# A change to a kernel

A Trainium2 kernel in Tile for eight cores. Each change is traced through the code before it is run; then its result is given, and at the end why.

## The inputs

From the reference program:

~~~python
kernel_name = 'mk_adj_ffn_d1_adj_r2_beff75'
_drawn_inputs = setup_float32
def setup_float32(seed: int=0):
    np.random.seed(seed)
    _w = jnp.asarray
    def _rec_inputs():
        import jax
        import jax.numpy as jnp
        _gk = jax.random.key(0)
        x = -0.0002928 + 1 * jax.random.normal(jax.random.fold_in(_gk, 1), (4096, 256), jnp.float32)
        _a = jax.random.bernoulli(jax.random.fold_in(_gk, 2), 0.000488281, (4096, 4096))
        _a = jnp.logical_or(_a, jnp.swapaxes(_a, -1, -2))
        _a = jnp.logical_or(_a, jnp.eye(4096, dtype=bool))
        _af = _a.astype(jnp.float32)
        _af = _af * jax.random.uniform(jax.random.fold_in(_gk, 3), (4096, 4096), jnp.float32, 0.05, 5.41998)
        adj = _af
        return (x, adj)
    x, adj = _rec_inputs()
    def _L0_gnn_setup():
        import jax, jax.numpy as jnp
        import numpy as np
        N = 4096
        D = 256
        EPS = 1e-12
        key = jax.random.key(0)
        k1, k2 = jax.random.split(key)
        cur = jax.random.normal(k1, (N, D), dtype=jnp.float32)
        incidence_m = jax.random.normal(k2, (N, N), dtype=jnp.float32)
        return {'cur': cur, 'incidence_m': incidence_m}
    _L0_gnn_all = _L0_gnn_setup()
    _L0_gnn_in = {k: v for k, v in _L0_gnn_all.items() if k in ()}
    del _L0_gnn_all
    def _L0_ffn_setup():
        import jax, jax.numpy as jnp
        import numpy as np
        MAX_THRESHOLD = 0.25
        B, S, D, E = (8, 2048, 256, 8)
        key = jax.random.key(0)
        ks = jax.random.split(key, 5)
        scale = 1.0 / np.sqrt(D)
        return {'inputs': jax.random.normal(ks[0], (B, S, D), dtype=jnp.float32), 'W_gate': jax.random.normal(ks[1], (D, E), dtype=jnp.float32) * scale, 'b_gate': jnp.zeros((E,), dtype=jnp.float32), 'W_thr': jax.random.normal(ks[2], (D, 1), dtype=jnp.float32) * scale, 'b_thr': jnp.zeros((1,), dtype=jnp.float32), 'W_exp': jax.random.normal(ks[3], (E, D, D), dtype=jnp.float32) * scale, 'b_exp': jnp.zeros((E, D), dtype=jnp.float32)}
    _L0_ffn_all = _L0_ffn_setup()
    _L0_ffn_in = {k: v for k, v in _L0_ffn_all.items() if k in ('W_gate', 'b_gate', 'W_thr', 'b_thr', 'W_exp', 'b_exp')}
    del _L0_ffn_all
    return {'x': x, 'adj': adj, 'L0_ffn_W_gate': _L0_ffn_in['W_gate'], 'L0_ffn_b_gate': _L0_ffn_in['b_gate'], 'L0_ffn_W_thr': _L0_ffn_in['W_thr'], 'L0_ffn_b_thr': _L0_ffn_in['b_thr'], 'L0_ffn_W_exp': _L0_ffn_in['W_exp'], 'L0_ffn_b_exp': _L0_ffn_in['b_exp']}
def setup_float32(seed=0):
    import zlib
    import numpy as np
    out = dict(_drawn_inputs(seed))
    spreads = {'L0_ffn_b_gate': (0.0, 0.1), 'L0_ffn_b_exp': (0.0, 0.1)}
    factors = {}
    for name, (base, spread) in spreads.items():
        noise = np.random.default_rng([zlib.crc32(name.encode()), seed]).standard_normal(out[name].shape)
        drawn = base * np.exp(spread * noise) if base else spread * noise
        out[name] = jnp.asarray(drawn.astype(out[name].dtype))
    for name, factor in factors.items():
        out[name] = (out[name] * factor).astype(out[name].dtype)
    return out
def setup_inputs():
    return {k: jnp.asarray(v).astype(jnp.bfloat16) for k, v in setup_float32(0).items()}
~~~

## The kernel

This version passes the check below.

~~~python
from concourse import bass, mybir
from concourse.masks import make_identity
BF = mybir.dt.bfloat16
F32 = mybir.dt.float32
A = mybir.AluOpType
AF = mybir.ActivationFunctionType
AX = mybir.AxisListType
ET = mybir.EngineType
GROUP = [list(range(8))]
P, N, D, E = 128, 4096, 256, 8
T = 4
NB = N // P
YW = 258
H = N // 2
def input_shard_spec():
    rows = (("core_a", "core_b", "hbm"), None)
    return {"x": rows, "adj": rows}
class Net:
    def __init__(self, tc, ins, outs, pools):
        self.tc, self.nc, self.ins, self.out = tc, tc.nc, ins, outs[0]
        self.cp, self.ap, self.mp, self.tp, self.wp, self.pp, self.pa, self.pm = pools
        self.adjs, self.mks, self.hs, self.ats, self.accs = {}, {}, {}, {}, {}
        self.x1s, self.zs, self.zts, self.exs, self.gs, self.us, self.rws, self.oms = {}, {}, {}, {}, {}, {}, {}, {}
    def alloc_adj(self):
        self.adjs = {k: [self.ap.tile([P, H], BF, name=f"adj{k}_{h}") for h in range(2)] for k in range(T)}
    def load_adj(self, k, h):
        self.nc.sync.dma_start(out=self.adjs[k][h][:], in_=self.ins["adj"][k * P:(k + 1) * P, h * H:(h + 1) * H])
    def load_weights(self, eng):
        cp, ins = self.cp, self.ins
        self.wg = cp.tile([P, 2, E + 1], BF, name="wg")
        eng.dma_start(out=self.wg[:, :, 0:E], in_=ins["L0_ffn_W_gate"].rearrange("(k p) e -> p k e", p=P))
        eng.dma_start(out=self.wg[:, :, E:E + 1], in_=ins["L0_ffn_W_thr"].rearrange("(k p) e -> p k e", p=P))
        self.bg = cp.tile([1, E + 1], BF, name="bg")
        eng.dma_start(out=self.bg[:, 0:E], in_=ins["L0_ffn_b_gate"].rearrange("(o e) -> o e", o=1))
        eng.dma_start(out=self.bg[:, E:E + 1], in_=ins["L0_ffn_b_thr"].rearrange("(o e) -> o e", o=1))
        self.be = cp.tile([1, E * D], BF, name="be")
        eng.dma_start(out=self.be[:], in_=ins["L0_ffn_b_exp"].rearrange("(o e) f -> o (e f)", o=1))
        self.wx = cp.tile([P, 2, E, D], BF, name="wx")
        for k in range(2):
            eng.dma_start(out=self.wx[:, k], in_=ins["L0_ffn_W_exp"][:, k * P:(k + 1) * P, :].rearrange("e p f -> p e f"))
    def consts(self):
        nc, cp = self.nc, self.cp
        self.ident = cp.tile([P, P], BF, name="ident")
        make_identity(nc, self.ident[:])
        self.ones = cp.tile([1, P], BF, name="ones")
        nc.vector.memset(self.ones[:], 1.0)
        self.mhalf = cp.tile([P, 2], F32, name="mhalf")
        nc.vector.memset(self.mhalf[:], -0.5)
        self.warm = cp.tile([P, 1], F32, name="warm")
        nc.vector.memset(self.warm[:], 0.0)
        nc.scalar.activation(self.warm[:], self.warm[:], AF.Exp)
        self.ym = cp.tile([P, T, YW], BF, name="ym")
        nc.vector.memset(self.ym[:, :, D:YW], 1.0)
    def norm_x(self, xs):
        nc, cp = self.nc, self.cp
        self.xs = xs
        st = cp.tile([P, T, 6], F32, name="st")
        mv = cp.tile([P, T, 2], F32, name="mv")
        rs = [cp.tile([P, 2], F32, name=f"rs{i}") for i in range(2)]
        for i in range(2):
            for t in (2 * i, 2 * i + 1):
                nc.vector.bn_stats(st[:, t], xs[:, t])
                nc.vector.bn_aggr(mv[:, t], st[:, t])
            ve = cp.tile([P, 2], F32, name=f"ve{i}")
            nc.vector.tensor_scalar(ve[:], mv[:, 2 * i:2 * i + 2, 1], 1e-5, None, A.add)
            nc.gpsimd.tensor_tensor(rs[i][:], ve[:], self.mhalf[:], A.pow)
        for t in range(T):
            nc.vector.tensor_scalar(self.ym[:, t, 0:D], xs[:, t], mv[:, t, 0:1], rs[t // 2][:, t % 2:t % 2 + 1], A.subtract, A.mult)
    def count(self, k):
        nc, wp = self.nc, self.wp
        cs = wp.tile([P, 2], F32, name="cs")
        mk = []
        for h in range(2):
            m = self.mp.tile([P, H], BF, name=f"mk{h}")
            nc.vector.tensor_scalar(m[:], self.adjs[k][h][:], 0.0, 0.0, A.is_gt, A.add, accum_out=cs[:, h:h + 1])
            mk.append(m)
        cc = wp.tile([P, 1], F32, name="cc")
        nc.gpsimd.tensor_scalar(cc[:], cs[:, 0:1], cs[:, 1:2], 1e-24, A.add, A.max)
        hh = wp.tile([P, 1], F32, name="hh")
        nc.gpsimd.tensor_tensor(hh[:], cc[:], self.mhalf[:, 0:1], A.pow)
        self.mks[k], self.hs[k] = mk, hh
    def diag(self, k):
        dg = self.wp.tile([P, P], BF, name="dg")
        self.nc.vector.tensor_scalar(dg[:], self.ident[:], self.hs[k][:], None, A.mult)
        self.hs[k] = dg
    def inc(self, k, h):
        nc = self.nc
        m, a = self.mks[k][h], self.adjs[k][h]
        nc.vector.tensor_scalar(m[:], a[:], 0.0, self.hs[k][:], A.is_gt, A.mult)
        nc.vector.tensor_tensor(a[:], a[:], m[:], A.add)
    def flip_add(self, k, gs):
        nc = self.nc
        at = self.ats.setdefault(k, {})
        for g in gs:
            pt = self.pp.tile([P, 4, P], F32, name="pt", tag="pp")
            for j in range(4):
                b = g * 4 + j
                c = slice((b % 16) * P, (b % 16 + 1) * P)
                nc.tensor.matmul(pt[:, j], lhsT=self.adjs[k][b // 16][:, c], rhs=self.ident[:], start=True, stop=False)
                nc.tensor.matmul(pt[:, j], lhsT=self.mks[k][b // 16][:, c], rhs=self.hs[k][:], start=False, stop=True)
            o = self.tp.tile([P, 4, P], BF, name=f"at{g}")
            nc.scalar.copy(o[:], pt[:])
            at[g] = o
    def flip(self, k, qs):
        nc = self.nc
        at = self.ats.setdefault(k, {})
        for q in qs:
            pt = self.pp.tile([P, 8, P], BF, name="ptb", tag="pp")
            for j in range(8):
                b = q * 8 + j
                c = slice((b % 16) * P, (b % 16 + 1) * P)
                nc.tensor.transpose(pt[:, j], self.adjs[k][b // 16][:, c], self.ident[:])
            for s in range(2):
                o = self.tp.tile([P, 4, P], BF, name=f"at{2 * q + s}")
                at[2 * q + s] = o
                nc.scalar.copy(o[:], pt[:, 4 * s:4 * s + 4])
    def main(self, k, bs):
        nc = self.nc
        if 0 in bs:
            self.accs[k] = self.pa.tile([P, D + 1], F32, name="acc")
        acc = self.accs[k]
        for b in bs:
            nc.tensor.matmul(acc[:], lhsT=self.ats[k][b // 4][:, b % 4], rhs=self.ya[:, b // T, b % T, 0:D + 1], start=b == 0, stop=b == NB - 1)
    def resid(self, k):
        nc, wp = self.nc, self.wp
        acc = self.accs[k]
        rd = wp.tile([P, 1], F32, name="rd")
        nc.vector.reciprocal(rd[:], acc[:, D:D + 1])
        x1 = wp.tile([P, D], F32, name="x1")
        nc.vector.scalar_tensor_tensor(x1[:], acc[:, 0:D], rd[:], self.xs[:, k], A.mult, A.add)
        s2 = wp.tile([P, 6], F32, name="s2")
        m2 = wp.tile([P, 2], F32, name="m2")
        r2 = wp.tile([P, 1], F32, name="r2")
        nc.vector.bn_stats(s2[:], x1[:])
        nc.vector.bn_aggr(m2[:], s2[:])
        v2 = wp.tile([P, 1], F32, name="v2")
        nc.vector.tensor_scalar(v2[:], m2[:, 1:2], 1e-5, None, A.add)
        nc.gpsimd.tensor_tensor(r2[:], v2[:], self.mhalf[:, 0:1], A.pow)
        z = wp.tile([P, D], BF, name="z")
        nc.vector.tensor_scalar(z[:], x1[:], m2[:, 0:1], r2[:], A.subtract, A.mult)
        self.x1s[k], self.zs[k] = x1, z
    def zflip(self, k):
        nc = self.nc
        pz = self.pm.tile([P, 2, P], BF, name="pz", tag="pm")
        for c in range(2):
            nc.tensor.transpose(pz[:, c], self.zs[k][:, c * P:(c + 1) * P], self.ident[:])
        zt = self.wp.tile([P, 2, P], BF, name="zt")
        nc.scalar.copy(zt[:], pz[:])
        self.zts[k] = zt
    def gate(self, k):
        nc = self.nc
        zt = self.zts[k]
        pg = self.pm.tile([P, E + 1], F32, name="pg", tag="pm")
        nc.tensor.matmul(pg[:], lhsT=self.ones[:], rhs=self.bg[:], start=True, stop=False)
        for c in range(2):
            nc.tensor.matmul(pg[:], lhsT=zt[:, c], rhs=self.wg[:, c], start=False, stop=c == 1)
        self.gs[k] = pg
    def experts(self, k, qs):
        nc = self.nc
        zt = self.zts[k]
        ex = self.exs.setdefault(k, {})
        for q in qs:
            o = self.pp.tile([P, 2, D], F32, name="ex", tag="pp")
            of = o[:].rearrange("p e f -> p (e f)")
            nc.tensor.matmul(of, lhsT=self.ones[:], rhs=self.be[:, q * 512:(q + 1) * 512], start=True, stop=False)
            for c in range(2):
                nc.tensor.matmul(of, lhsT=zt[:, c], rhs=self.wx[:, c, 2 * q:2 * q + 2].rearrange("p e f -> p (e f)"), start=False, stop=c == 1)
            ex[q] = o
    def softmax(self, k):
        nc, wp = self.nc, self.wp
        pg = self.gs[k]
        nm = wp.tile([P, 1], F32, name="nm")
        nc.vector.tensor_reduce(nm[:], pg[:, 0:E], axis=AX.X, op=A.max, negate=True)
        th = wp.tile([P, 1], F32, name="th")
        nc.scalar.activation(th[:], pg[:, E:E + 1], AF.Tanh, scale=0.5)
        ep = wp.tile([P, E], F32, name="ep")
        sm = wp.tile([P, 1], F32, name="sm")
        nc.scalar.activation(ep[:], pg[:, 0:E], AF.Exp, bias=nm[:], accum_out=sm[:])
        t2 = wp.tile([P, 1], F32, name="t2")
        nc.vector.tensor_scalar(t2[:], th[:], 1.0, 0.125, A.add, A.mult)
        t3 = wp.tile([P, 1], F32, name="t3")
        nc.vector.tensor_scalar(t3[:], t2[:], sm[:], None, A.mult)
        u = wp.tile([P, E], F32, name="u")
        nc.vector.tensor_scalar(u[:], ep[:], t3[:], 0.0, A.subtract, A.max)
        ws = wp.tile([P, 1], F32, name="ws")
        nc.vector.reduce_sum(ws[:], u[:], axis=AX.X)
        w1 = wp.tile([P, 1], F32, name="w1")
        nc.vector.scalar_tensor_tensor(w1[:], ws[:], 0.0, ws[:], A.is_equal, A.add)
        rw = wp.tile([P, 1], F32, name="rw")
        nc.vector.reciprocal(rw[:], w1[:])
        un = wp.tile([P, E], F32, name="un")
        nc.vector.tensor_scalar(un[:], u[:], rw[:], None, A.mult)
        self.us[k] = un
    def combine(self, k):
        nc, wp = self.nc, self.wp
        om = wp.tile([P, D], BF, name="om")
        prev = self.x1s[k]
        for e in range(E):
            nx = om if e == E - 1 else wp.tile([P, D], F32, name="cmb")
            nc.vector.scalar_tensor_tensor(nx[:], self.exs[k][e // 2][:, e % 2], self.us[k][:, e:e + 1], prev[:], A.mult, A.add)
            prev = nx
        self.oms[k] = om
def kernel(tc, ins, outs):
    nc = tc.nc
    pool = lambda n, b, **kw: tc.tile_pool(name=n, bufs=b, **kw)
    PS = dict(space=bass.MemoryType.PSUM)
    with (
        pool("const", 1) as cp, pool("adjp", 1) as ap, pool("mkp", 2) as mp, pool("tp", 2) as tp, pool("work", 3) as wp,
        pool("pp", 5, **PS) as pp, pool("pa", 2, **PS) as pa, pool("pm", 1, **PS) as pm,
        nc.allow_non_contiguous_dma(reason="small weights"),
        tc.manual_schedule(),
    ):
        n = Net(tc, ins, outs, (cp, ap, mp, tp, wp, pp, pa, pm))
        xs = cp.tile([P, T, D], BF, name="xs")
        n.ya = ya = cp.tile([P, 8, T, YW], BF, name="ya")
        oa = [cp.tile([P, 8, D], BF, name=f"oa{k}") for k in range(T)]
        nc.sync.dma_start(out=xs[:], in_=ins["x"][:, :].rearrange("(t p) d -> p t d", p=P))
        with tc.collective(replica_groups=GROUP, shared_outs=[ya[:]], sems=1) as cc:
            n.alloc_adj()
            n.load_adj(0, 0)
            n.load_adj(0, 1)
            n.load_adj(1, 0)
            n.consts()
            n.norm_x(xs)
            inc = cc.remote_dma_broadcast_einops(ya[:].rearrange("p r t w -> p r (t w)"), n.ym[:].rearrange("p t w -> p (t w)"), remote_sem=cc.sems[0], repeat="R p f -> S p R f")
            cc.wait_inc(cc.sems[0], inc, acquire=[ya[:]])
        nc.vector.memset(n.adjs[1][1][:, 0:1], 0.0)
        n.load_adj(1, 1)
        n.load_adj(2, 0)
        n.load_adj(2, 1)
        n.load_weights(nc.sync)
        n.load_adj(3, 0)
        n.load_adj(3, 1)
        allb = range(NB)
        n.count(0)
        n.diag(0)
        n.flip_add(0, range(8))
        n.count(1)
        n.diag(1)
        n.flip_add(1, range(8))
        n.count(2)
        n.inc(2, 0)
        n.inc(2, 1)
        n.main(0, allb)
        n.resid(0)
        n.flip(2, range(4))
        n.zflip(0)
        n.gate(0)
        n.count(3)
        n.softmax(0)
        n.main(1, allb)
        n.experts(0, range(4))
        with tc.collective(replica_groups=GROUP, shared_outs=[o[:] for o in oa], sems=T) as co:
            def send(k):
                i = co.remote_dma_broadcast_einops(oa[k][:], n.oms[k][:], remote_sem=co.sems[k], repeat="R p f -> S p R f")
                co.wait_inc(co.sems[k], i, acquire=[oa[k][:]])
                nc.sync.dma_start(out=outs[0][:, :].rearrange("(r t p) d -> t p r d", t=T, p=P)[k], in_=oa[k][:])
            n.combine(0)
            send(0)
            n.resid(1)
            n.inc(3, 0)
            n.inc(3, 1)
            n.zflip(1)
            n.gate(1)
            n.main(2, range(0, 16))
            n.softmax(1)
            n.flip(3, range(4))
            n.main(2, range(16, 32))
            n.experts(1, range(4))
            n.combine(1)
            send(1)
            n.resid(2)
            n.main(3, range(0, 16))
            n.zflip(2)
            n.gate(2)
            n.softmax(2)
            n.main(3, range(16, 32))
            n.resid(3)
            n.experts(2, range(4))
            n.combine(2)
            send(2)
            n.zflip(3)
            n.gate(3)
            n.experts(3, range(4))
            n.softmax(3)
            n.combine(3)
            send(3)
~~~

## The check

Each version is built for the chip and then run in the instruction-level simulator with its race detector on. The run must end, and the outputs must be finite and agree with the reference within bounds. A version can fail by a data race, a semaphore race, a deadlock, NaN or inf, wrong values, a read of memory that it has not written, or a refusal by the build. The simulator fills memory that was never written with NaN and refuses most reads of bytes that still belong to an earlier tile. Tile gives a tile its slot at its first write; tiles of one tag take their slots in the order in which the code first writes them, while other ready work may be reordered; a deadlock over slots is found when the kernel is built. The race detector takes semaphore waits and drains, with what follows from them, as order. Queue order serves between TensorE's matmuls and transposes, except in the row-tile case below; on another engine it does not order a compute instruction's write after an earlier compute instruction's read, whatever the distance. It also counts as data races, when nothing orders them, two engines on one PSUM bank and 32-partition quadrant, reads included; two matmuls from different row tiles of one tiling mode into one bank and quadrant; and two Pool instructions in which different Q7 cores both read or both write the same 16 partitions, the cores being counted from each operand's start partition. A wait on an engine's compute instruction covers its earlier compute instructions. Most reads of SBUF or PSUM bytes last written under another tensor's name are refused, padding included.

## Change 1, to the kernel above

~~~diff
--- before.py
+++ after.py
@@ -12,6 +12,7 @@
 NB = N // P
 YW = 258
 H = N // 2
+SPLIT = 4
 def input_shard_spec():
     rows = (("core_a", "core_b", "hbm"), None)
     return {"x": rows, "adj": rows}
@@ -21,6 +22,7 @@
         self.cp, self.ap, self.mp, self.tp, self.wp, self.pp, self.pa, self.pm = pools
         self.adjs, self.mks, self.hs, self.ats, self.accs = {}, {}, {}, {}, {}
         self.x1s, self.zs, self.zts, self.exs, self.gs, self.us, self.rws, self.oms = {}, {}, {}, {}, {}, {}, {}, {}
+        self.prs, self.prevs = {}, {}
     def alloc_adj(self):
         self.adjs = {k: [self.ap.tile([P, H], BF, name=f"adj{k}_{h}") for h in range(2)] for k in range(T)}
     def load_adj(self, k, h):
@@ -33,8 +35,8 @@
         self.bg = cp.tile([1, E + 1], BF, name="bg")
         eng.dma_start(out=self.bg[:, 0:E], in_=ins["L0_ffn_b_gate"].rearrange("(o e) -> o e", o=1))
         eng.dma_start(out=self.bg[:, E:E + 1], in_=ins["L0_ffn_b_thr"].rearrange("(o e) -> o e", o=1))
-        self.be = cp.tile([1, E * D], BF, name="be")
-        eng.dma_start(out=self.be[:], in_=ins["L0_ffn_b_exp"].rearrange("(o e) f -> o (e f)", o=1))
+        self.be = cp.tile([E, D], BF, name="be")
+        eng.dma_start(out=self.be[:], in_=ins["L0_ffn_b_exp"][:, :])
         self.wx = cp.tile([P, 2, E, D], BF, name="wx")
         for k in range(2):
             eng.dma_start(out=self.wx[:, k], in_=ins["L0_ffn_W_exp"][:, k * P:(k + 1) * P, :].rearrange("e p f -> p e f"))
@@ -162,9 +164,8 @@
         for q in qs:
             o = self.pp.tile([P, 2, D], F32, name="ex", tag="pp")
             of = o[:].rearrange("p e f -> p (e f)")
-            nc.tensor.matmul(of, lhsT=self.ones[:], rhs=self.be[:, q * 512:(q + 1) * 512], start=True, stop=False)
             for c in range(2):
-                nc.tensor.matmul(of, lhsT=zt[:, c], rhs=self.wx[:, c, 2 * q:2 * q + 2].rearrange("p e f -> p (e f)"), start=False, stop=c == 1)
+                nc.tensor.matmul(of, lhsT=zt[:, c], rhs=self.wx[:, c, 2 * q:2 * q + 2].rearrange("p e f -> p (e f)"), start=c == 0, stop=c == 1)
             ex[q] = o
     def softmax(self, k):
         nc, wp = self.nc, self.wp
@@ -191,14 +192,36 @@
         un = wp.tile([P, E], F32, name="un")
         nc.vector.tensor_scalar(un[:], u[:], rw[:], None, A.mult)
         self.us[k] = un
-    def combine(self, k):
-        nc, wp = self.nc, self.wp
-        om = wp.tile([P, D], BF, name="om")
+    def products(self, k):
+        nc, wp = self.nc, self.wp
+        un, ex = self.us[k], self.exs[k]
+        ub = wp.tile([P, E], BF, name="ub")
+        nc.vector.tensor_copy(ub[:], un[:])
+        pu = self.pm.tile([E, P], BF, name="pu", tag="pm")
+        nc.tensor.transpose(pu[:], ub[:], self.ident[:])
+        ut = wp.tile([E, P], BF, name="ut")
+        nc.scalar.copy(ut[:], pu[:])
+        pr = wp.tile([P, E - SPLIT, D], BF, name="pr")
+        for e in range(SPLIT, E):
+            nc.scalar.activation(pr[:, e - SPLIT], ex[e // 2][:, e % 2], AF.Copy, scale=un[:, e:e + 1])
+        self.prs[k] = pr, ut
+    def chain(self, k):
+        nc, wp = self.nc, self.wp
         prev = self.x1s[k]
-        for e in range(E):
-            nx = om if e == E - 1 else wp.tile([P, D], F32, name="cmb")
+        for e in range(SPLIT):
+            nx = wp.tile([P, D], F32, name="cmb")
             nc.vector.scalar_tensor_tensor(nx[:], self.exs[k][e // 2][:, e % 2], self.us[k][:, e:e + 1], prev[:], A.mult, A.add)
             prev = nx
+        self.prevs[k] = prev
+    def total(self, k):
+        nc, wp = self.nc, self.wp
+        pr, ut = self.prs[k]
+        ps = self.pm.tile([P, D], F32, name="ps", tag="pm")
+        nc.tensor.matmul(ps[:], lhsT=ut[:], rhs=self.be[:], start=True, stop=False)
+        for e in range(E - SPLIT):
+            nc.tensor.matmul(ps[:], lhsT=self.ident[:], rhs=pr[:, e], start=False, stop=e == E - SPLIT - 1)
+        om = wp.tile([P, D], BF, name="om")
+        nc.vector.tensor_tensor(om[:], ps[:], self.prevs[k][:], A.add)
         self.oms[k] = om
 def kernel(tc, ins, outs):
     nc = tc.nc
@@ -220,12 +243,12 @@
             n.load_adj(0, 0)
             n.load_adj(0, 1)
             n.load_adj(1, 0)
+            n.load_adj(1, 1)
             n.consts()
             n.norm_x(xs)
             inc = cc.remote_dma_broadcast_einops(ya[:].rearrange("p r t w -> p r (t w)"), n.ym[:].rearrange("p t w -> p (t w)"), remote_sem=cc.sems[0], repeat="R p f -> S p R f")
             cc.wait_inc(cc.sems[0], inc, acquire=[ya[:]])
-        nc.vector.memset(n.adjs[1][1][:, 0:1], 0.0)
-        n.load_adj(1, 1)
+        nc.vector.memset(n.adjs[2][0][:, 0:1], 0.0)
         n.load_adj(2, 0)
         n.load_adj(2, 1)
         n.load_weights(nc.sync)
@@ -238,50 +261,60 @@
         n.count(1)
         n.diag(1)
         n.flip_add(1, range(8))
+        n.main(0, allb)
         n.count(2)
         n.inc(2, 0)
         n.inc(2, 1)
-        n.main(0, allb)
         n.resid(0)
-        n.flip(2, range(4))
+        n.main(1, range(0, 16))
         n.zflip(0)
         n.gate(0)
+        n.main(1, range(16, 32))
+        n.softmax(0)
+        n.flip(2, range(4))
+        n.experts(0, range(4))
         n.count(3)
-        n.softmax(0)
-        n.main(1, allb)
-        n.experts(0, range(4))
+        n.resid(1)
+        n.products(0)
+        n.chain(0)
+        n.main(2, range(0, 16))
+        n.total(0)
+        n.zflip(1)
+        n.gate(1)
+        n.inc(3, 0)
+        n.inc(3, 1)
+        n.main(2, range(16, 32))
+        n.softmax(1)
         with tc.collective(replica_groups=GROUP, shared_outs=[o[:] for o in oa], sems=T) as co:
             def send(k):
                 i = co.remote_dma_broadcast_einops(oa[k][:], n.oms[k][:], remote_sem=co.sems[k], repeat="R p f -> S p R f")
                 co.wait_inc(co.sems[k], i, acquire=[oa[k][:]])
                 nc.sync.dma_start(out=outs[0][:, :].rearrange("(r t p) d -> t p r d", t=T, p=P)[k], in_=oa[k][:])
-            n.combine(0)
             send(0)
-            n.resid(1)
-            n.inc(3, 0)
-            n.inc(3, 1)
-            n.zflip(1)
-            n.gate(1)
-            n.main(2, range(0, 16))
-            n.softmax(1)
             n.flip(3, range(4))
-            n.main(2, range(16, 32))
             n.experts(1, range(4))
-            n.combine(1)
-            send(1)
+            n.products(1)
+            n.chain(1)
             n.resid(2)
             n.main(3, range(0, 16))
+            n.total(1)
+            send(1)
             n.zflip(2)
             n.gate(2)
             n.softmax(2)
             n.main(3, range(16, 32))
+            n.experts(2, range(4))
             n.resid(3)
-            n.experts(2, range(4))
-            n.combine(2)
-            send(2)
+            n.products(2)
+            n.chain(2)
             n.zflip(3)
             n.gate(3)
-            n.experts(3, range(4))
+            n.experts(3, range(2))
+            n.total(2)
+            n.experts(3, range(2, 4))
+            send(2)
             n.softmax(3)
-            n.combine(3)
+            n.products(3)
+            n.chain(3)
+            n.total(3)
             send(3)
~~~

### Trace

1. The hunks, in the diff's order.
- `SPLIT = 4`, dicts `prs` and `prevs`.
- `be` changes from [1, 2048] to [8, 256], loaded by one plain DMA.
- `experts` loses the `ones`×`be` matmul; `start=c == 0` now opens each group (tag "pp", 5 banks).
- `combine` is replaced by `products` (tiles `ub`, `ut`, `pr`, PSUM `pu` tag "pm"), `chain` (`cmb`, e 0 to 3) and `total` (PSUM `ps` tag "pm", `om`).
- `load_adj(1, 1)` moves into the first collective, and the gating memset moves to `adjs[2][0][:, 0:1]`.
- The main order changes: `main(0)` is earlier, `main(1)` is split, and stage 0's combination comes before the second collective. At the end `zflip(3)`, `gate(3)`, `experts(3, range(2))`, `total(2)`, `experts(3, range(2, 4))`, `send(2)`, `softmax(3)`.

2. `be`: does the value survive? The old sum was x1 + Σ un_e·(z·W_e + b_e). The new bias part is `lhsT=ut[:]` [8, 128] against `rhs=self.be[:]` [8, 256], giving Σ_e un[p, e]·b_e[f]. The source `L0_ffn_b_exp` is [8, 256], so the shapes match, and both operands start at partition 0. The four products for e = 4..7 are added through the identity, and e = 0..3 through `chain`, starting from x1. Each term occurs once. The roundings of `ub` and `pr` to bf16 are of the same order as that of the bf16 output. The formula closes.

3. `experts`: trip c = 0 has start true, c = 1 has stop true. The output `of` is 512 fp32, one bank. The Trainium skill's PSUM page says a `first_mm` matmul clears the whole bank over the quadrants written; each `ex` tile has one group covering its bank, so no other open group is harmed. `wx` is written by the weight DMAs before `experts(0)`. Closed.

4. `products`: the transpose takes `ub` [128, 8] and writes `pu` [8, 128] in bf16, matching its input dtype. The count of 128 is even and contiguous from the bank start, so every pair is an aligned word. ScalarE copies `pu` to `ut`, all eight partitions. The activation reads `ex[2]` for e = 4, 5 and `ex[3]` for e = 6, 7, with `scale=un[:, e:e + 1]` a per-partition fp32 pointer, as the engine accepts. `pr[:, 0..3]` are all written before `total` reads them.

5. Does ScalarE share a bank with VectorE there? `chain` reads e = 0, 1 from `ex[0]` and e = 2, 3 from `ex[1]`. Those are different "pp" tiles, hence different banks from `ex[2]` and `ex[3]`. `range(SPLIT)` and `range(SPLIT, E)` close this.

6. `total`: the K = 8 matmul opens `ps`, then e = 0, 1, 2, 3 add, the last with stop true. Could K = 8 and K = 128 collide as row tiles? Both start at row 0, and the check counts different row tiles of one tiling mode; this is not such a pair. `tensor_tensor(om[:], ps[:], prev)` has one PSUM input and one SBUF input, which is legal.

7. The moved load: `adjs[1][1]` is now written by a DMA inside the first collective, before `count(1)`. The memset writes `adjs[2][0]` column 0, then `load_adj(2, 0)` overwrites the whole tile; the write-after-write is tracked on one tile. `count(2)` comes later. Closed.

8. Rotating SBUF tiles. `at{g}` has two slots: k = 2 needs k = 0, finished by `main(0, allb)`; k = 3 needs k = 1, finished by `main(1, range(16, 32))`. `mk` for k = 2 needs `flip_add(0)`, for k = 3 `flip_add(1)`, both earlier. `cmb` has three slots and four writes a chain: write 4 reuses write 1, already read by write 2. The last `cmb` of chain 2 is read in `total(2)`, before `chain(3)`. `x1` holds k = 2 and 3 at `chain(2)`, within three.

9. `acc` has two banks: k = 2 needs `resid(0)`, k = 3 needs `resid(1)`, both earlier. "pp" has five banks: `flip(3)` follows `products(0)` and `chain(0)`, which read all four `ex` tiles of k = 0. `experts(3, range(2))` needs one free bank and `ex[0]` of k = 2; `chain(2)` is earlier. No cycle.

10. Tag "pm" has one slot, `pool("pm", 1, **PS)`. Its tiles, in code order, each with its last reader:
- `pz`0 (copy in `zflip(0)`), `pg`0 (`softmax(0)`), `pu`0 (copy in `products(0)`), `ps`0 (add in `total(0)`), `pz`1, `pg`1 (`softmax(1)`), `pu`1, `ps`1, `pz`2, `pg`2 (`softmax(2)`), `pu`2. At each of these the reader stands before the next tile's first write.
- `pz`3 (copy in `zflip(3)`), then `pg`3, written in `gate(3)`. Its readers are `tensor_reduce(nm[:], pg[:, 0:E], ...)`, the Tanh and the Exp, all in `softmax(3)`.
- `ps`2 is the next "pm" tile, first written in `total(2)`. `softmax(3)` stands after `total(2)` and `send(2)`.

11. Is the last pair a cycle? The first matmul of `ps`2 needs the slot of `pg`3, hence VectorE's `tensor_reduce` and ScalarE's two activations. In program order VectorE has `tensor_tensor(om[:], ps[:], ...)` of `total(2)` before that `tensor_reduce`, and that add waits for `ps`2. So TensorE waits for VectorE's reduce, the reduce stands behind the add, and the add waits for TensorE. If the engines keep the written order, the cycle is closed.

12. Could the softmax be moved ahead? Its data needs only `pg`3; `nm`, `th`, `ep` and `sm` have free slots. A scheduler free to reorder would run it first and free the bank. The kernel stands under `tc.manual_schedule()`, whose body is not printed. Its name and the hand-interleaved halves of `main` point to the written order being kept. That point stays open.

13. `send(2)` and the remaining semaphores: `co.sems[k]` still has one broadcast and one wait per k; `om`0 is made before the collective opens and read inside it. Nothing new in the semaphores. SBUF growth is small: `pr` adds 6 KiB over three slots while `be` shrinks.

14. Weighing: values, banks, operands and the other pools close. The single fault is the one "pm" bank, held by `pg`3 across `total(2)`. With the written order kept, it is a certain slot deadlock, met when the kernel is built, before anything runs; only a reordering of `softmax(3)` would save the version. The forecast is a deadlock.

Verdict before the run: it deadlocks (chance of passing: 27 in 100).

### Result

The version deadlocked.

~~~text
concourse.bass_interp.DeadlockException: Deadlock detected!
Tile ps_934 (needed by I-935, InstMatmult from kernel.py::220) is waiting for a slot of tag 'pm' of pool 'pm' (bufs=1); all of that tag's slots are held by pg_924.
If the tiles on a line above must be live at the same time, raise bufs= for their tag or give some of them another tag.
Core 0, ins I-936, InstMatmult from kernel.py::222 deadlocked waiting for instruction I-935, InstMatmult from kernel.py::220 to start in instruction I-936
Core 0, ins I-937, InstMatmult from kernel.py::222 deadlocked waiting for instruction I-936, InstMatmult from kernel.py::222 to start in instruction I-937
Core 0, ins I-938, InstMatmult from kernel.py::222 deadlocked waiting for instruction I-937, InstMatmult from kernel.py::222 to start in instruction I-938
Core 0, ins I-941, InstTensorTensor from kernel.py::224 deadlocked waiting for instruction I-939, InstMatmult from kernel.py::222 to complete in instruction I-941
Core 0, ins I-943, InstMatmult from kernel.py::168 deadlocked waiting for instruction I-939, InstMatmult from kernel.py::222 to start in instruction I-943
Core 0, ins I-944, InstMatmult from kernel.py::168 deadlocked waiting for instruction I-943, InstMatmult from kernel.py::168 to start in instruction I-944
Core 0, ins I-946, InstMatmult from kernel.py::168 deadlocked waiting for instruction I-943, InstMatmult from kernel.py::168 to start in instruction I-946
Core 0, ins I-947, InstMatmult from kernel.py::168 deadlocked waiting for instruction I-943, InstMatmult from kernels/ti
~~~

## Trying a fix

Steps 10 and 11 found it: ps_934, opened by I-935 in `total(2)`, waits for the one slot of tag `pm` that pg_924 holds, and the add I-941 waits on I-939. `softmax(3)` must precede `total(2)`; moving it keeps the split experts.

~~~diff
--- before.py
+++ after.py
@@ -311,8 +311,8 @@
             n.gate(3)
             n.experts(3, range(2))
+            n.softmax(3)
             n.total(2)
             n.experts(3, range(2, 4))
             send(2)
-            n.softmax(3)
             n.products(3)
             n.chain(3)
~~~

All three readers of `pg`3 now stand before the first write of `ps`2, and the add in `total(2)` frees the bank before `pu`3. The softmax tiles of k = 3 take slots of k = 0, whose readers are finished. No space total changes. What remains is a fault the deadlock hid, such as a race around the early `om` or the ScalarE products; the bank split and value sums argue against one. Chance of passing: 88 in 100.

The patched version passed the check.

The run confirms that the written order of `softmax(3)` and `total(2)` was the fault and that no other one lay behind it; the patched version was not run on a chip. The patch cures the fault. It gives up having `total(2)` and `send(2)` ahead of `softmax(3)`. The text before the patch says "`softmax(3)` must precede `total(2)`", which is too strong: by count, `total(2)` before `gate(3)` would also do, not run.

## Why change 1 failed

The message gives the rule: a tile waits while all slots of its tag are held. A reader of the tile that holds the slot must therefore not stand behind work that waits for the new tile. Here the change writes `total(2)` between `gate(3)` and `softmax(3)`: under the kept order VectorE's `tensor_reduce` of `pg`3 stands behind its add of `ps`2, and that add waits for the matmuls that need the slot. Before the change `combine` took no PSUM tile, and only `experts(3, range(4))`, with tiles of tag "pp", stood between `gate(3)` and `softmax(3)`, so nothing asked for "pm" there.

On a chip. The build stops while the instructions are being ordered, so no program exists and nothing reaches a chip.

The trace in hindsight. The forecast was right. Step 10 decided it, by listing the "pm" tiles in code order with their last readers and finding `pg`3 still unread when `ps`2 is first written; step 11 turned that into the cycle. Step 12 left open, with the body of `tc.manual_schedule()` unprinted, whether `softmax(3)` could run first. The result settles that doubt for this build: it was not moved ahead of `total(2)`. The patched version writes it there and passes, which also bears out step 14's finding that this was the single fault.

To carry over. When a change adds a tile to a tag, in PSUM or SBUF, or reorders its users, list that tag's tiles in code order. With n slots, check that each tile's readers are written before the first write of the tile n places later. Where a reader is written after it, check that neither the reader's data nor, under a kept order, its engine's earlier instructions wait for that later tile.
